# A change to a kernel

A Trainium2 kernel in raw Bass for eight cores. Each change is traced through the code before it is run; then its result is given, and at the end why.

## The inputs

From the reference program:

~~~python
kernel_name = 'mk_seq_preln_d1_jaxref_2048_50e964'
def setup_inputs(seed: int = 0):
    np.random.seed(seed)
    _w = jnp.asarray
    def _L0_attn_setup():
        import jax, jax.numpy as jnp
        import numpy as np
        EPS = 1e-06
        def rms_norm(x, weight):
            xf = x.astype(jnp.float32)
            normed = xf * jax.lax.rsqrt(jnp.mean(xf * xf, axis=-1, keepdims=True) + EPS)
            return normed.astype(x.dtype) * weight
        B, S, E = (2, 4096, 2048)
        H, D, M = (16, 128, 1024)
        key = jax.random.key(seed)
        ks = jax.random.split(key, 8)
        std = 0.02
        return {'query_input': jax.random.normal(ks[0], (B, S, E), dtype=jnp.float32), 'W_in': jax.random.normal(ks[1], (H * D, E), dtype=jnp.float32) * std, 'W_q': jax.random.normal(ks[2], (D, D), dtype=jnp.float32) * std, 'W_k': jax.random.normal(ks[3], (D, D), dtype=jnp.float32) * std, 'W_v': jax.random.normal(ks[4], (D, D), dtype=jnp.float32) * std, 'stored_patterns': jax.random.normal(ks[5], (H, M, D), dtype=jnp.float32) * std, 'norm_query_w': jnp.ones((E,), dtype=jnp.float32), 'norm_retrieved_w': jnp.ones((H * D,), dtype=jnp.float32), 'beta': jnp.asarray(1.0, dtype=jnp.float32)}
    _L0_attn_in = _L0_attn_setup()
    def _L0_ffn_setup():
        import jax, jax.numpy as jnp
        import numpy as np
        HIDDEN = 2048
        INTER = 8192
        B, S = (4, 1024)
        def _qmatmul(x, w_int8, scale):
            y = jnp.einsum('bsh,ho->bso', x, w_int8.astype(x.dtype))
            return y * scale
        key = jax.random.key(seed)
        ks = jax.random.split(key, 7)
        x = jax.random.normal(ks[0], (B, S, HIDDEN), dtype=jnp.float32)
        w_gate = jax.random.randint(ks[1], (HIDDEN, INTER), -128, 128, dtype=jnp.int32).astype(jnp.int8)
        w_up = jax.random.randint(ks[2], (HIDDEN, INTER), -128, 128, dtype=jnp.int32).astype(jnp.int8)
        w_down = jax.random.randint(ks[3], (INTER, HIDDEN), -128, 128, dtype=jnp.int32).astype(jnp.int8)
        s_gate = jax.random.uniform(ks[4], (INTER,), dtype=jnp.float32) * 0.02 + 0.001
        s_up = jax.random.uniform(ks[5], (INTER,), dtype=jnp.float32) * 0.02 + 0.001
        s_down = jax.random.uniform(ks[6], (HIDDEN,), dtype=jnp.float32) * 0.02 + 0.001
        return {'x': x, 'w_gate': w_gate, 'w_up': w_up, 'w_down': w_down, 's_gate': s_gate, 's_up': s_up, 's_down': s_down}
    _L0_ffn_in = _L0_ffn_setup()
    _d = {
        "L0_attn_query_input": _L0_attn_in["query_input"],
        "L0_attn_W_in": _L0_attn_in["W_in"],
        "L0_attn_W_q": _L0_attn_in["W_q"],
        "L0_attn_W_k": _L0_attn_in["W_k"],
        "L0_attn_W_v": _L0_attn_in["W_v"],
        "L0_attn_stored_patterns": _L0_attn_in["stored_patterns"],
        "L0_attn_norm_query_w": _L0_attn_in["norm_query_w"],
        "L0_attn_norm_retrieved_w": _L0_attn_in["norm_retrieved_w"],
        "L0_attn_beta": _L0_attn_in["beta"],
        "L0_ffn_w_gate": _L0_ffn_in["w_gate"],
        "L0_ffn_w_up": _L0_ffn_in["w_up"],
        "L0_ffn_w_down": _L0_ffn_in["w_down"],
        "L0_ffn_s_gate": _L0_ffn_in["s_gate"],
        "L0_ffn_s_up": _L0_ffn_in["s_up"],
        "L0_ffn_s_down": _L0_ffn_in["s_down"],
    }
    _x0 = _d["L0_attn_query_input"]
    _d["L0_attn_query_input"] = jax.random.normal(jax.random.fold_in(jax.random.key(seed), 1), (2, 4096, 2048), dtype=_x0.dtype)
    del _x0
    return _d
~~~

## The kernel

This version passes the check below. Parts that the changes do not touch are left out, as marked.

~~~python
import numpy as np
import ml_dtypes
from contextlib import ExitStack
import concourse.bass as bass
import concourse.mybir as mybir
from concourse.bass_utils import run_bass_kernel_spmd
F32 = mybir.dt.float32
BF16 = mybir.dt.bfloat16
I8 = mybir.dt.int8
I32 = mybir.dt.int32
U8 = mybir.dt.uint8
AF = mybir.ActivationFunctionType
ALU = mybir.AluOpType
NCORE = 8
T = 1024
NT = 8
HT = 512
E = 2048
EC = 16
H = 16
D = 128
M = 1024
MC = 8
II = 8192
IC = 64
NQ = 4
EPS_LN = 1e-5
EPS_RMS = 1e-6
O_KT = 0
O_V = 32768
VW = 130
O_ET = 66048
O_PJ = 82432
O_A = 84480
# ... lines 35 to 48 stand in the diff
        self.n = 0
        self.ops = []
        self.seen = {}
    def wait(self, *toks):
        for tok in toks:
            if tok is None:
                continue
            sem, val = tok
            if self.seen.get(id(sem), 0) >= val:
                continue
            self.seen[id(sem)] = val
            self.ops.append(lambda En, s=sem, v=val: En.wait_ge(s, v))
    def do(self, fn, *toks):
        self.wait(*toks)
        self.ops.append(fn)
    def tick(self, fn, *toks):
        self.wait(*toks)
        self.n += 1
        self.ops.append(lambda En, fn=fn, s=self.sem: fn(En).then_inc(s, 1))
        return (self.sem, self.n)
class Slot:
    def __init__(self, sem):
        self.sem = sem
        self.n = 0
    def dma(self, lane, dst, src, *toks):
        lane.wait(*toks)
        self.n += 16
        lane.ops.append(lambda En, d=dst, s=src, h=self.sem: En.dma_start(out=d, in_=s).then_inc(h, 16))
        return (self.sem, self.n)
def _build_nc():
    nc = bass.Bass("TRN2", target_bir_lowering=False)
    def din(name, shape, dt):
        return nc.dram_tensor(name, shape, dt, kind="ExternalInput").ap()
    x_d = din("x", [NT, 128, E], F32)
    win_d = din("winT", [H, 128, E], F32)
    wq_d = din("wq", [128, 128], F32)
    wk_d = din("wk", [128, 128], F32)
    wvT_d = din("wvT", [128, 128], F32)
    patT_d = din("patT", [H, 128, M], F32)
    nqw_d = din("nqw", [128, EC], F32)
    wr_d = din("wr", [128, E], F32)
    sd_d = din("sd", [128, E], F32)
    sgc_d = din("sgc", [128, IC], F32)
    suc_d = din("suc", [128, IC], F32)
    beta_d = din("beta", [128, 1], F32)
    wg_d = din("wg", [IC, 128, E], I8)
    wu_d = din("wu", [IC, 128, E], I8)
    wd_d = din("wd", [NQ, 16, 128, E], I8)
    id_d = din("ident", [128, 128], BF16)
    out_d = nc.dram_tensor("out", [NT, 128, E], F32, kind="ExternalOutput").ap()
    x1sp_d = nc.dram_tensor("x1sp", [NT, 128, E], F32, kind="ExternalOutput").ap()
    ctx = ExitStack()
    with ctx:
        def sb(name, cols, dt):
            return ctx.enter_context(nc.sbuf_tensor(name, [128, cols], dt))
        AR = sb("arena", ARENA, U8)
        ARb = AR.bitcast(BF16)
        ARf = AR.bitcast(F32)
        ident = sb("ident_s", 128, BF16)
        wq = sb("wq_s", 128, BF16)
        wk = sb("wk_s", 128, BF16)
        wvT = sb("wvT_s", 128, BF16)
        gm = sb("gm_s", 128, BF16)
        nqw = sb("nqw_s", EC, F32)
        sgc = sb("sgc_s", IC, F32)
# ... lines 114 to 126 stand in the diff
        n2 = sb("n2_s", NT, F32)
        nwa = sb("nwa_s", 8, F32)
        nwb = sb("nwb_s", 8, F32)
        nwi = sb("nwi_s", 8, I32)
        def bv(off, n):
            return ARb[:, off // 2: off // 2 + n]
        def fv(off, n):
            return ARf[:, off // 4: off // 4 + n]
        PS = ctx.enter_context(nc.psum_tensor("PS", [128, 4096], F32))
        PSb = PS.bitcast(BF16)
        def sem(name):
            return ctx.enter_context(nc.semaphore(name))
        pe = Lane(sem("pe"))
        act = Lane(sem("act"))
        dve = Lane(sem("dve"))
# ... lines 142 to 147 stand in the diff
        s_pat = [Slot(sem("dp%d" % i)) for i in range(2)]
        s_wr = Slot(sem("dwr"))
# ... lines 150 to 161 stand in the diff
        kT = bv(O_KT, 16384)
        v3 = bv(O_V, H * MC * VW).rearrange("p (g c) -> p g c", c=VW)
        eT = [bv(O_ET + i * 8192, 4096) for i in range(2)]
        pj = [bv(O_PJ + i * 1024, 512) for i in range(2)]
        A = bv(O_A, NT * E)
# ... lines 167 to 190 stand in the diff
            slots += [(0, h), (1, h)]
        slots += [(1, h) for h in range(A_ONLY)]
        NS = len(slots)
        w_heads = []
        w_index = []
        for hf, h in slots:
            if not w_heads or w_heads[-1] != h:
                w_heads.append(h)
            w_index.append(len(w_heads) - 1)
        e_heads = []
        for hf, h in slots:
            if h not in e_heads:
                e_heads.append(h)
        t_w = {}
        w_done = {}
        t_pat = {}
        pat_done = {}
        def load_w(n):
            if n < len(w_heads) and n not in t_w:
                t_w[n] = s_w[n % 4].dma(pool, wb[n % 4], win_d[w_heads[n]], w_done.get(n - 4))
        def load_pat(n):
            if n < H and n not in t_pat:
                t_pat[n] = s_pat[n % 2].dma(pool, patb[n % 2], patT_d[e_heads[n]], pat_done.get(n - 2))
        load_pat(0)
        load_w(0)
        pool.wait(t_x[3])
        load_pat(1)
# ... lines 218 to 248 stand in the diff
        def ln_cols(j, t):
            mv, r, c = mv1[:, 2 * j:2 * j + 2], r1[:, 2 * j:2 * j + 2], c1[:, 4 * j:4 * j + 4]
            t_nb = dve.tick(lambda En: En.tensor_scalar(c[:, 0:1], mv[:, 0:1], r[:, 1:2], -1.0,
                                                        ALU.mult, ALU.mult), t)
            dve.do(lambda En: En.tensor_scalar(c[:, 1:2], mv[:, 0:1], r[:, 0:1], -1.0, ALU.mult, ALU.mult))
            t_c1[j] = dve.tick(lambda En: En.tensor_scalar(c[:, 2:3], r[:, 0:1], 1.0, None, ALU.add))
            return t_nb
        def ln_apply(j, t_nb):
            r, c = r1[:, 2 * j:2 * j + 2], c1[:, 4 * j:4 * j + 4]
            t_nqs[j] = act.tick(lambda En: En.activation(ns[j % 2], xb[j % 4], AF.Identity, bias=c[:, 0:1],
                                                         scale=r[:, 1:2]), t_nb, t_x[j], nsfree[j % 2])
        def transposed(b, src, k0, n, *toks):
            pb = PSb[:, b * 1024: b * 1024 + n * 128]
            pe.wait(*bank_free[b], *toks)
            for i in range(n):
                f = lambda En, i=i: En.transpose(pb[:, i * 128:(i + 1) * 128],
                                                 src[:, (k0 + i) * 128:(k0 + i + 1) * 128], ident[:])
                if i < n - 1:
                    pe.do(f)
# ... lines 268 to 318 stand in the diff
                dst = kT[:, h * M + c * 512: h * M + (c + 1) * 512]
                src = bank(b)
            else:
                for i in range(4):
                    mc = (c - 2) * 4 + i
                    f = lambda En, i=i, mc=mc: En.matmul(bank(b, 128, i * 128), pat[:, mc * 128:(mc + 1) * 128],
                                                         wvT[:], start=True, stop=True)
                    if i < 3:
                        pe.do(f)
                    else:
                        t = pe.tick(f)
                g = h * MC + (c - 2) * 4
                dst = v3[:, g:g + 4, 0:D]
                src = bank(b).rearrange("p (g d) -> p g d", d=D)
            if c == 3:
                pat_done[n] = t
                load_pat(n + 2)
            if eng is act:
                t = act.tick(lambda En: En.activation(dst, src, AF.Copy), t)
            else:
                t = dve.tick(lambda En: En.tensor_copy(dst, src), t)
            bank_free[b] = [t]
            (t_kT if c < 2 else t_v).setdefault(h, []).append(t)
        t_pj = {}
        def proj(s, k0, k1):
            hf, h = slots[s]
            n = w_index[s]
            if k0 == 0:
                pe.wait(t_w[n], *t_nqT[hf], *bank_free[6])
            w = wb[n % 4]
            for ec in range(k0, k1):
                f = lambda En, ec=ec: En.matmul(bank(6), w[:, ec * 128:(ec + 1) * 128], nqT[hf][:, ec, :],
# ... lines 351 to 353 left out
            if k1 == EC:
                t = pe.tick(f)
                if s + 1 == NS or w_index[s + 1] != n:
                    w_done[n] = t
                    load_w(n + 4)
                t_pj[s] = dve.tick(lambda En: En.tensor_copy(pj[s % 2], bank(6)), t)
                bank_free[6] = [t_pj[s]]
        t_exp = {}
        def scores(s, p):
            hf, h = slots[s]
            b = 2 * (p % 2)
            pe.wait(t_pj[s], t_kT[h][p // 2], *bank_free[b], *bank_free[b + 1])
            for i in range(2):
                mc = 2 * p + i
                f = lambda En, i=i, mc=mc: En.matmul(bank(b + i), kT[:, h * M + mc * 128: h * M + (mc + 1) * 128],
                                                     pj[s % 2], start=True, stop=True)
                if i == 0:
                    pe.do(f)
                else:
                    t = pe.tick(f)
            t = act.tick(lambda En: En.activation(eT[s % 2][:, p * 1024:(p + 1) * 1024], bank(b, 1024), AF.Exp), t)
            bank_free[b] = [t]
            bank_free[b + 1] = [t]
            t_exp[s] = t
        t_A = [None, None]
        def values(s, j):
            hf, h = slots[s]
            b = 4 + j // 2
            o = (j % 2) * 132
            if j % 2 == 0:
                pe.wait(*bank_free[b])
            pe.wait(t_exp[s], *t_v[h], t_ones)
            for mc in range(MC):
                f = lambda En, mc=mc: En.matmul(bank(b, 129, o),
                                                eT[s % 2][:, mc * 512 + j * 128: mc * 512 + (j + 1) * 128],
                                                v3[:, h * MC + mc, 0:129], start=(mc == 0), stop=(mc == MC - 1))
                if mc < MC - 1:
                    pe.do(f)
                else:
                    t = pe.tick(f)
# ... lines 394 to 400 stand in the diff
                             t, *(t_nqs if hf else t_nqs[:4]))
                bank_free[b] = [t]
                t_A[hf] = t
# ... lines 404 to 487 stand in the diff
                nxt = e_heads.index(slots[s + 1][1])
            for p in range(4):
                scores(s, p)
# ... lines 491 to 502 stand in the diff
        fuse = bv(O_FUSE, IC * T).rearrange("p (ic t) -> p ic t", t=T)
        items = [(ic, (0,)) for ic in range(N_HALF)] + [(ic, (1,)) for ic in range(N_HALF)]
        items += [(ic, (0, 1)) for ic in range(N_HALF, IC)]
        NI = len(items)
# ... lines 507 to 513 stand in the diff
                return
            ic = items[i][0]
            a, b = (2 * i) % 4, (2 * i) % 4 + 1
            if i < 2:
                n0 = len(w_heads)
                f0 = [w_done[n] for n in range(n0 - 4, n0)]
            else:
                f0 = [up_done[i - 2]]
            t_wg[i] = (s_w[a].dma(pool, wb[a], wg_d[ic], *f0), s_w[b].dma(pool, wb[b], wu_d[ic], *f0))
        load_gu(0)
        load_gu(1)
        def item(i, late=None):
            ic, hfs = items[i]
            nh = len(hfs)
            if nh == 1:
                bg = 2 * (i % 2)
                bu = bg + 1
            else:
                bg = 4 * (i % 2)
                bu = bg + 2
            wg, wu = wb[(2 * i) % 4], wb[(2 * i) % 4 + 1]
            for k, (b0, w) in enumerate(((bg, wg), (bu, wu))):
                pe.wait(t_wg[i][k])
                for n, hf in enumerate(hfs):
                    pe.wait(*bank_free[b0 + n], *t_x1T[hf])
                    for hc in range(EC):
                        f = lambda En, n=n, hf=hf, hc=hc, b0=b0, w=w: En.matmul(
                            bank(b0 + n), w[:, hc * 128:(hc + 1) * 128], x1T[hf][:, hc, :],
                            start=(hc == 0), stop=(hc == EC - 1))
                        if n == nh - 1 and hc == EC - 1:
                            t = pe.tick(f)
                        else:
                            pe.do(f)
                if k == 0:
                    t_g = t
                    if late is not None:
                        late()
                else:
                    t_u = t
            up_done[i] = t_u
            load_gu(i + 2)
# ... lines 555 to 564 stand in the diff
                bank_free[bu + n] = [t]
            t_fuse[ic] = t
        pv_done = [None]
        def tail_values():
            for j in range(4):
                values(NS - 1, j)
            pv_done[0] = (pe.sem, pe.n)
        for i in range(NI):
            if i == 0:
                item(0, tail_values)
            else:
                if i == N_HALF:
                    for _ in side:
                        pass
                    t_gend = (dve.sem, dve.n)
                item(i)
                for _ in range(4):
                    step(side)
        sdt = fv(O_WR, 2048)
        wdb = [bv(O_X + i * 4096, 2048) for i in range(3)] + [bv(O_NQT + i * 4096, 2048) for i in range(5)]
# ... lines 585 to 591 stand in the diff
        wd_done = {}
        def load_wd(g):
            if g < NG and g not in t_wd:
                toks = [wd_done.get(g - 8)]
                if g < 8:
                    toks += g_end if g < 3 else [h_end]
                t_wd[g] = s_wd[g % 8].dma(pool, wdb[g % 8], wd_d[g // 16, g % 16], *toks)
        for g in range(8):
            load_wd(g)
        fb = [bg for bg in range(8)]
        jorder = fb[4:] + fb[:4] if (NI - 1) % 2 == 0 else fb[:4] + fb[4:]
        t_xr = {}
        ep = {}
        t_out = {}
        pairs = [(q, j) for q in range(NQ) for j in jorder]
        def load_xr(k):
            if k < len(pairs):
                q, j = pairs[k]
                t_xr[k] = s_xr[k % 4].dma(act, xr[k % 4], x1sp_d[j][:, q * 512:(q + 1) * 512],
                                          t_spill[j], ep.get(k - 4), h_end)
        for k in range(4):
            load_xr(k)
        def epilogue(k, t):
            q, j = pairs[k]
            o = ob[k % 4]
# ... lines 617 to 623 stand in the diff
        def down(q, g, j, c):
            ic = g * 4 + c
            return lambda En: En.matmul(bank(j), fuse[:, ic, j * 128:(j + 1) * 128],
                                        wdb[(q * 16 + g) % 8][:, c * 512:(c + 1) * 512],
                                        start=(ic == 0), stop=(ic == IC - 1))
        for q in range(NQ):
            for g in range(14):
                pe.wait(t_wd[q * 16 + g], *[t_fuse[g * 4 + c] for c in range(4)])
                for j in jorder:
                    if g == 0:
                        pe.wait(*bank_free[j])
                    for c in range(4):
                        if j == jorder[-1] and c == 3:
                            wd_done[q * 16 + g] = pe.tick(down(q, g, j, c))
                        else:
                            pe.do(down(q, g, j, c))
                load_wd(q * 16 + g + 8)
            pe.wait(t_wd[q * 16 + 14], t_wd[q * 16 + 15], *t_fuse[56:])
            for k, j in enumerate(jorder):
                for g in (14, 15):
                    for c in range(4):
                        if g == 15 and c == 3:
                            t = pe.tick(down(q, g, j, c))
                        else:
                            pe.do(down(q, g, j, c))
                epilogue(q * 8 + k, t)
            wd_done[q * 16 + 14] = t
            wd_done[q * 16 + 15] = t
            load_wd(q * 16 + 22)
            load_wd(q * 16 + 23)
        for k in range(len(pairs) - 4, len(pairs)):
            sp.wait(t_out[k])
# ... lines 656 to 659 left out
        blk.sync(lambda En: [f(En) for f in sp.ops])
# ... lines 661 to 663 left out
def _get_nc():
    if _NC_CACHE[0] is None:
        _NC_CACHE[0] = _build_nc()
    return _NC_CACHE[0]
def _prepare(L0_attn_query_input, L0_attn_W_in, L0_attn_W_q, L0_attn_W_k, L0_attn_W_v,
# ... lines 669 to 674 left out
    B, S, E_ = x.shape
    xt = x.reshape(B * S, E_)
    winT = np.ascontiguousarray(f32(L0_attn_W_in).reshape(H, 128, EC, 128).transpose(0, 3, 2, 1)).reshape(H, 128, E)
    wq = np.ascontiguousarray(f32(L0_attn_W_q))
    wk = np.ascontiguousarray(f32(L0_attn_W_k))
    wvT = np.ascontiguousarray(f32(L0_attn_W_v).T)
    patT = np.ascontiguousarray(f32(L0_attn_stored_patterns).transpose(0, 2, 1))
    nqw = np.ascontiguousarray(f32(L0_attn_norm_query_w).reshape(EC, 128).T)
    wr = np.ascontiguousarray(np.broadcast_to(f32(L0_attn_norm_retrieved_w), (128, E)))
    sd = np.ascontiguousarray(np.broadcast_to(f32(L0_ffn_s_down), (128, E)))
    sgc = np.ascontiguousarray(f32(L0_ffn_s_gate).reshape(IC, 128).T)
    suc = np.ascontiguousarray(f32(L0_ffn_s_up).reshape(IC, 128).T)
    beta = np.ascontiguousarray(np.broadcast_to(f32(L0_attn_beta).reshape(1, 1), (128, 1)))
# ... lines 688 to 690 left out
    wg = np.ascontiguousarray(wg8.reshape(EC, 128, IC, 128).transpose(2, 1, 0, 3)).reshape(IC, 128, E)
    wu = np.ascontiguousarray(wu8.reshape(EC, 128, IC, 128).transpose(2, 1, 0, 3)).reshape(IC, 128, E)
    wd = np.ascontiguousarray(wd8.reshape(16, 4, 128, NQ, 512).transpose(3, 0, 2, 1, 4)).reshape(NQ, 16, 128, E)
    ident = np.eye(128, dtype=ml_dtypes.bfloat16)
    shared = dict(winT=winT, wq=wq, wk=wk, wvT=wvT, patT=patT, nqw=nqw, wr=wr, sd=sd,
                  sgc=sgc, suc=suc, beta=beta, wg=wg, wu=wu, wd=wd, ident=ident)
    in_maps = []
    for c in range(NCORE):
        xs = np.ascontiguousarray(xt[c * T:(c + 1) * T].reshape(NT, 128, E))
        in_maps.append(dict(shared, x=xs))
    return in_maps, (B, S, E_)
def kernel(**inputs):
    in_maps, (B, S, E_) = _prepare(**inputs)
# ... lines 704 to 707 left out
~~~

## The check

Each version is built for the chip and then run in the instruction-level simulator with its race detector on. The run must end, and the outputs must be finite and agree with the reference within bounds. A version can fail by a data race, a semaphore race, a deadlock, NaN or inf, wrong values, a read of memory that it has not written, or a refusal by the build. The simulator fills memory that was never written with NaN and refuses most reads of bytes that still belong to an earlier tile.

## Change 1, to the kernel above

~~~diff
--- before.py
+++ after.py
@@ -35,14 +35,16 @@
 O_NS = 117248
 O_PAT = 125440
 O_FUSE = 0
-O_NQT = 131072
-O_X = 163840
-O_T3 = 180224
-O_WR = 184320
-O_W = 192512
-ARENA = 208896
+O_SG = 131072
+O_NQT = 133632
+O_X = 166400
+O_T3 = 182784
+O_WR = 184832
+O_W = 193024
+ARENA = 209408
 A_ONLY = 8
-N_HALF = 9
+B_START = 2
+N_HALF = 10
 class Lane:
     def __init__(self, sem):
         self.sem = sem
@@ -114,13 +116,14 @@
         suc = sb("suc_s", IC, F32)
         beta = sb("beta_s", 1, F32)
         bsig = sb("bsig_s", 1, F32)
-        rs = sb("rs_s", NT * H, F32)
+        rs = sb("rs_s", 16, F32)
         bns = sb("bns_s", 4 * 24, F32)
         mv1 = sb("mv1_s", NT * 2, F32)
         u1 = sb("u1_s", NT * 2, F32)
         r1 = sb("r1_s", NT * 2, F32)
         c1 = sb("c1_s", NT * 4, F32)
-        ssq = sb("ssq_s", NT, F32)
+        ssq = sb("ssq_s", 2 * NT, F32)
+        ssm = sb("ssm_s", NT, F32)
         rq = sb("rq_s", NT, F32)
         mv2 = sb("mv2_s", NT * 2, F32)
         r2 = sb("r2_s", NT, F32)
@@ -142,6 +145,8 @@
         pool = Lane(sem("pool"))
         sp = Lane(sem("sp"))
         s_const = Slot(sem("dconst"))
+        s_beta = Slot(sem("dbeta"))
+        s_sc = Slot(sem("dsc"))
         s_small = Slot(sem("dsmall"))
         s_x = [Slot(sem("dx%d" % i)) for i in range(4)]
         s_w = [Slot(sem("dw%d" % i)) for i in range(4)]
@@ -150,12 +155,14 @@
         s_spill = [Slot(sem("dsp%d" % i)) for i in range(NT)]
         s_wd = [Slot(sem("dwd%d" % i)) for i in range(8)]
         s_sd = Slot(sem("dsd"))
+        s_xg = [Slot(sem("dxg%d" % i)) for i in range(3)]
         s_xr = [Slot(sem("dxr%d" % i)) for i in range(4)]
         s_out = [Slot(sem("dout%d" % i)) for i in range(4)]
         def bank(b, n=512, at=0):
             return PS[:, b * 512 + at: b * 512 + at + n]
         bank_free = [[] for _ in range(8)]
         xb = [fv(O_X, 2048), fv(O_X + 8192, 2048), fv(O_A + 16384, 2048), fv(O_A + 24576, 2048)]
+        xg = [fv(O_X, 2048), fv(O_X + 8192, 2048), fv(O_PAT, 2048)]
         ns = [bv(O_NS, 2048), bv(O_NS + 4096, 2048)]
         wb = [bv(O_W + i * 4096, 2048) for i in range(4)]
         patb = [bv(O_PAT + i * 2048, 1024) for i in range(2)]
@@ -167,24 +174,17 @@
         A3 = A.rearrange("p (j c) -> p j c", c=E)
         nqT = [bv(O_NQT + hf * 16384, 8192).rearrange("p (ec t) -> p ec t", t=HT) for hf in range(2)]
         x1T = nqT
-        t3 = fv(O_T3, 1024)
+        t3 = fv(O_T3, 512)
         wr = fv(O_WR, 2048)
         t_x = [None] * NT
-        t_x[0] = s_x[0].dma(sp, xb[0], x_d[0])
-        t_x[1] = s_x[1].dma(sp, xb[1], x_d[1])
-        for dst, src in ((ident, id_d), (nqw, nqw_d), (beta, beta_d)):
+        for j in range(4):
+            t_x[j] = s_x[j].dma(sp, xb[j], x_d[j])
+        t_beta = s_beta.dma(act, beta[:], beta_d)
+        for dst, src in ((ident, id_d), (nqw, nqw_d)):
             t_const = s_const.dma(act, dst[:], src)
         for dst, src in ((wk, wk_d), (wq, wq_d), (wvT, wvT_d)):
             t_small = s_small.dma(pool, dst[:], src)
-        t_x[2] = s_x[2].dma(sp, xb[2], x_d[2])
-        t_x[3] = s_x[3].dma(sp, xb[3], x_d[3])
-        for dst, src in ((sgc, sgc_d), (suc, suc_d)):
-            t_const = s_const.dma(act, dst[:], src)
-        t_bsig = act.tick(lambda En: En.activation(bsig[:], beta[:], AF.Sigmoid), t_const)
-        t = pe.tick(lambda En: En.matmul(bank(7, 128), wk[:], wq[:], start=True, stop=True), t_small)
-        t_gm = dve.tick(lambda En: En.tensor_scalar(gm[:], bank(7, 128), bsig[:, 0:1], None, ALU.mult),
-                        t, t_bsig)
-        bank_free[7] = [t_gm]
+        t_bsig = act.tick(lambda En: En.activation(bsig[:], beta[:], AF.Sigmoid), t_beta)
         t_ones = dve.tick(lambda En: En.memset(v3[:, :, D:VW], 1.0))
         slots = [(0, h) for h in range(A_ONLY)]
         for h in range(A_ONLY, H):
@@ -218,31 +218,38 @@
         load_w(1)
         load_w(2)
         load_w(3)
-        def newton(dst, src, n, *toks):
-            ya, yb, yi = nwa[:, 0:n], nwb[:, 0:n], nwi[:, 0:n]
+        def newton(dst, src, n, steps, *toks):
+            yi = nwi[:, 0:n]
             t = dve.tick(lambda En: En.tensor_scalar(yi, src.bitcast(I32), 1, None,
                                                      ALU.logical_shift_right), *toks)
             t = dve.tick(lambda En: En.tensor_scalar(dst.bitcast(I32), yi, -1.0, 1597463007.0,
                                                      ALU.mult, ALU.add), t)
-            for _ in range(3):
+            return newton_steps(dst, src, n, steps, t)
+        def newton_steps(dst, src, n, steps, t):
+            ya, yb = nwa[:, 0:n], nwb[:, 0:n]
+            for _ in range(steps):
                 t = dve.tick(lambda En: En.tensor_tensor(ya, dst, dst, ALU.mult), t)
                 t = dve.tick(lambda En: En.scalar_tensor_tensor(yb, ya, -0.5, src, ALU.mult, ALU.mult), t)
                 t = dve.tick(lambda En: En.scalar_tensor_tensor(dst, yb, 1.5, dst, ALU.add, ALU.mult), t)
             return t
-        def moments(xt, k, mv, *toks):
+        def moments(xt, k, mv, i0, i1, *toks):
             st = bns[:, k * 24:(k + 1) * 24]
             dve.wait(*toks)
-            for i in range(4):
+            for i in range(i0, i1):
                 t = dve.tick(lambda En, i=i: En.bn_stats(st[:, i * 6:(i + 1) * 6],
                                                          xt[:, i * 512:(i + 1) * 512]))
-            return dve.tick(lambda En: En.bn_aggr(mv, st), t)
+            if i1 == 4:
+                t = dve.tick(lambda En: En.bn_aggr(mv, st), t)
+            return t
         t_c1 = [None] * NT
         t_nqs = [None] * NT
         nsfree = [None, None]
         t_nqT = [[], []]
-        def ln_in(j):
+        def ln_in(j, i0=0, i1=4):
             u, mv = u1[:, 2 * j:2 * j + 2], mv1[:, 2 * j:2 * j + 2]
-            t = moments(xb[j % 4], j % 4, mv, t_x[j])
+            t = moments(xb[j % 4], j % 4, mv, i0, i1, t_x[j])
+            if i1 < 4:
+                return None
             dve.do(lambda En: En.tensor_scalar(u[:, 0:1], mv[:, 1:2], EPS_LN, None, ALU.add), t)
             return dve.tick(lambda En: En.tensor_scalar(u[:, 1:2], mv[:, 1:2], 1.0 + EPS_RMS,
                                                         EPS_RMS * EPS_LN, ALU.mult, ALU.add), t)
@@ -268,51 +275,90 @@
                 else:
                     t = pe.tick(f)
             return pb.rearrange("p (k t) -> p k t", t=128), t
-        def nqT_part(j, k0, n, b):
+        def nqT_part(j, k0, n, b, eng=dve):
             pb, t = transposed(b, ns[j % 2], k0, n, t_nqs[j], t_const)
             if k0 + n == EC:
                 nsfree[j % 2] = t
             hf, o = j // 4, (j % 4) * 128
-            w3 = nqw[:, k0:k0 + n].unsqueeze(2).to_broadcast([128, n, 128])
-            t = dve.tick(lambda En: En.tensor_tensor(nqT[hf][:, k0:k0 + n, o:o + 128], pb, w3, ALU.mult),
-                         t, t_const)
+            if eng is dve:
+                w3 = nqw[:, k0:k0 + n].unsqueeze(2).to_broadcast([128, n, 128])
+                t = dve.tick(lambda En: En.tensor_tensor(nqT[hf][:, k0:k0 + n, o:o + 128], pb, w3, ALU.mult),
+                             t, t_const)
+            else:
+                act.wait(t)
+                for i in range(n):
+                    t = act.tick(lambda En, i=i: En.activation(nqT[hf][:, k0 + i, o:o + 128], pb[:, i, :], AF.Identity,
+                                                               scale=nqw[:, k0 + i:k0 + i + 1]))
             bank_free[b] = [t]
             t_nqT[hf].append(t)
-        for j in range(4):
-            u, r = u1[:, 2 * j:2 * j + 2], r1[:, 2 * j:2 * j + 2]
-            t = ln_in(j)
-            t = dve.tick(lambda En, u=u: En.reciprocal(u, u), t)
-            t = act.tick(lambda En, u=u, r=r: En.sqrt(r, u), t)
-            t_nb = ln_cols(j, t)
-            ln_apply(j, t_nb)
-            if j >= 1:
-                nqT_part(j - 1, 0, 8, 2 * ((j - 1) % 2))
-                nqT_part(j - 1, 8, 8, 2 * ((j - 1) % 2) + 1)
-        nqT_part(3, 0, 8, 2)
-        nqT_part(3, 8, 8, 3)
-        for j in range(4, NT):
-            t_x[j] = s_x[j % 4].dma(sp, xb[j % 4], x_d[j], t_nqs[j - 4], t_w[1])
-        t_wr = s_wr.dma(sp, wr, wr_d)
-        def rows_b():
-            for jj in (4, 6):
+        def first_rows():
+            t_s = [None] * 4
+            for j in range(4):
+                u, r = u1[:, 2 * j:2 * j + 2], r1[:, 2 * j:2 * j + 2]
+                t = ln_in(j)
+                t = dve.tick(lambda En, u=u: En.reciprocal(u, u), t)
+                t_s[j] = act.tick(lambda En, u=u, r=r: En.sqrt(r, u), t)
+                if j >= 1:
+                    nqT_part(j - 1, 0, 8, 2 * ((j - 1) % 2))
+                t_nb = ln_cols(j, t_s[j])
+                ln_apply(j, t_nb)
+                if j >= 1:
+                    nqT_part(j - 1, 8, 8, 2 * ((j - 1) % 2) + 1, act)
+                if j == 1:
+                    t = pe.tick(lambda En: En.matmul(bank(7, 128), wk[:], wq[:], start=True, stop=True), t_small)
+                    tg[0] = dve.tick(lambda En: En.tensor_scalar(gm[:], bank(7, 128), bsig[:, 0:1], None, ALU.mult),
+                                     t, t_bsig)
+                    bank_free[7] = [tg[0]]
+                if j == 2:
+                    kv(0, 0, act, 4)
+                    kv(0, 1, act, 5)
+            nqT_part(3, 0, 8, 2)
+            nqT_part(3, 8, 8, 3, act)
+            kv(0, 2, dve, 6)
+            kv(0, 3, dve, 7)
+        def second_rows():
+            jobs = {}
+            def at(s, p, f):
+                jobs.setdefault((s, p), []).append(f)
+            tk = {}
+            def nw(jj, part):
+                d, u = r1[:, 2 * jj:2 * jj + 4], u1[:, 2 * jj:2 * jj + 4]
+                if part == 0:
+                    tk[jj] = newton(d, u, 4, 1, tk[jj + 1])
+                else:
+                    t = newton_steps(d, u, 4, 2, tk[jj])
+                    for j in (jj, jj + 1):
+                        tk[j] = ln_cols(j, t)
+            def stats(j, i0, i1):
+                tk[j] = ln_in(j, i0, i1)
+            for k, jj in ((0, 4), (1, 6)):
+                s0 = B_START + 2 * k if k == 0 else B_START + 1
                 for j in (jj, jj + 1):
-                    t = ln_in(j)
-                    yield
-                t = newton(r1[:, 2 * jj:2 * jj + 4], u1[:, 2 * jj:2 * jj + 4], 4, t)
-                for j in (jj, jj + 1):
-                    ln_apply(j, ln_cols(j, t))
-                yield
-                for j in (jj, jj + 1):
-                    yield
-                    nqT_part(j, 0, 8, 7)
-                    yield
-                    nqT_part(j, 8, 8, 7)
+                    for i in (0, 2):
+                        if k == 0:
+                            s, p = s0, 2 * (j - jj) + i // 2
+                        else:
+                            s, p = (s0, 2 + i // 2) if j == jj else (s0 + 1, i // 2)
+                        at(s, p, lambda j=j, i=i: stats(j, i, i + 2))
+            at(B_START + 1, 0, lambda: nw(4, 0))
+            at(B_START + 1, 1, lambda: nw(4, 1))
+            at(B_START + 1, 1, lambda: ln_apply(4, tk[4]))
+            at(B_START + 1, 3, lambda: ln_apply(5, tk[5]))
+            at(B_START + 3, 0, lambda: nw(6, 0))
+            at(B_START + 3, 1, lambda: nw(6, 1))
+            at(B_START + 3, 1, lambda: ln_apply(6, tk[6]))
+            at(B_START + 4, 0, lambda: ln_apply(7, tk[7]))
+            for i, j in enumerate(range(4, NT)):
+                at(B_START + 2 + i, 2, lambda j=j: nqT_part(j, 0, 8, 6))
+                at(B_START + 2 + i, 3, lambda j=j: nqT_part(j, 8, 8, 6))
+            return jobs
         t_kT = {}
+        tg = [None]
         t_v = {}
         def kv(n, c, eng, b=7):
             h = e_heads[n]
             pat = patb[n % 2]
-            pe.wait(t_pat[n], t_gm, *bank_free[b])
+            pe.wait(t_pat[n], tg[0], *bank_free[b])
             if c < 2:
                 t = pe.tick(lambda En: En.matmul(bank(b), gm[:], pat[:, c * 512:(c + 1) * 512],
                                                  start=True, stop=True))
@@ -394,7 +440,8 @@
             if j % 2 == 1:
                 u3 = bank(b, 264).rearrange("p (j c) -> p j c", c=132)
                 j0 = hf * 4 + j - 1
-                r = rs[:, h * NT + j0: h * NT + j0 + 2]
+                i0 = 4 * (s % 4) + j - 1
+                r = rs[:, i0:i0 + 2]
                 t = dve.tick(lambda En: En.reciprocal(r, u3[:, :, 128]), t)
                 t = dve.tick(lambda En: En.tensor_tensor(A3[:, j0:j0 + 2, h * 128:(h + 1) * 128], u3[:, :, 0:128],
                                                          r.unsqueeze(2).to_broadcast([128, 2, 128]), ALU.mult),
@@ -404,84 +451,106 @@
         t_spill = [None] * NT
         t_x1T = [[], []]
         t_x1n = [None] * NT
+        def load_x(j, *toks):
+            t_x[j] = s_xg[j % 3].dma(sp, xg[j % 3], x_d[j], *toks)
+        def squares(j, c, *toks):
+            n = 1024
+            t = act.tick(lambda En: En.activation(ns[j % 2][:, 0:n], A3[:, j, c * n:(c + 1) * n], AF.Square,
+                                                  accum_out=ssq[:, 2 * j + c:2 * j + c + 1]), nsfree[j % 2], *toks)
+            nsfree[j % 2] = t
+            t_ssq[(j, c)] = t
+        t_ssq = {}
+        def x1T_part(hf, j, k0, b):
+            pb, t = transposed(b, ns[j % 2], k0, 8, t_x1n[j])
+            if k0 == 8:
+                nsfree[j % 2] = t
+            o = (j % 4) * 128
+            t = dve.tick(lambda En: En.tensor_copy(x1T[hf][:, k0:k0 + 8, o:o + 128], pb), t)
+            bank_free[b] = [t]
+            t_x1T[hf].append(t)
         def rows_g(hf, banks):
-            js = [hf * 4 + i for i in range(4)]
-            j0 = js[0]
-            for j in js:
-                if j < j0 + 2:
-                    t_x[j] = s_x[j % 2].dma(sp, xb[j % 2], x_d[j], t_nqs[NT - 1],
-                                            t_spill[j - 2] if j >= 2 else None, t_x1n[j - 2] if j >= 2 else None)
-                t_ssq = act.tick(lambda En, j=j: En.activation(ns[j % 2], A3[:, j, :], AF.Square,
-                                                               accum_out=ssq[:, j:j + 1]),
-                                 t_A[hf], nsfree[j % 2])
-                nsfree[j % 2] = t_ssq
-                if j % 2 == 1:
-                    yield
-            q = rq[:, j0:j0 + 4]
-            t = dve.tick(lambda En: En.tensor_scalar(ssq[:, j0:j0 + 4], ssq[:, j0:j0 + 4], 1.0 / E, EPS_RMS,
-                                                     ALU.mult, ALU.add), t_ssq)
-            t_rq = newton(q, ssq[:, j0:j0 + 4], 4, t)
+            j0 = hf * 4
+            js = [j0 + i for i in range(4)]
+            for c in (0, 1):
+                for j in js:
+                    if (j, c) not in t_ssq:
+                        squares(j, c, t_A[hf])
+                        if j % 2 == 1:
+                            yield
+            q, m = rq[:, j0:j0 + 4], ssm[:, j0:j0 + 4]
+            s2 = ssq[:, 2 * j0:2 * j0 + 8].rearrange("p (j c) -> p j c", c=2)
+            t = dve.tick(lambda En: En.tensor_tensor(m, s2[:, :, 0], s2[:, :, 1], ALU.add),
+                         *[t_ssq[(j, c)] for j in js for c in (0, 1)])
+            t = dve.tick(lambda En: En.tensor_scalar(m, m, 1.0 / E, EPS_RMS, ALU.mult, ALU.add), t)
+            t_rq = newton(q, m, 4, 3, t)
             yield
+            late = []
+            def some(n):
+                for _ in range(min(n, len(late))):
+                    f = late.pop(0)
+                    if f is not None:
+                        f()
             for jj in (j0, j0 + 2):
                 pair = (jj, jj + 1)
                 for j in pair:
-                    x = xb[j % 2]
+                    x = xg[j % 3]
                     c = c1[:, 4 * j:4 * j + 4]
-                    t = dve.tick(lambda En, x=x, c=c: En.tensor_scalar(x, x, c[:, 2:3], c[:, 1:2], ALU.mult, ALU.add),
-                                 t_x[j], t_c1[j], t_rq)
-                    for hh in range(2):
-                        cs = slice(hh * 1024, (hh + 1) * 1024)
-                        t = dve.tick(lambda En, cs=cs, j=j: En.scalar_tensor_tensor(t3, A3[:, j, cs], rq[:, j:j + 1],
-                                                                               wr[:, cs], ALU.mult, ALU.mult),
-                                     t, t_wr)
-                        t = dve.tick(lambda En, cs=cs, x=x: En.tensor_tensor(x[:, cs], x[:, cs], t3, ALU.add), t)
-                        if hh == 0:
+                    dve.wait(t_x[j], t_c1[j], t_rq)
+                    for hh in range(4):
+                        cs = slice(hh * 512, (hh + 1) * 512)
+                        t = dve.tick(lambda En, cs=cs, j=j: En.scalar_tensor_tensor(
+                            t3, A3[:, j, cs], rq[:, j:j + 1], wr[:, cs], ALU.mult, ALU.mult), t, t_wr)
+                        t = dve.tick(lambda En, cs=cs, x=x, c=c: En.scalar_tensor_tensor(
+                            x[:, cs], x[:, cs], c[:, 2:3], t3, ALU.mult, ALU.add), t)
+                        if hh % 2 == 1:
+                            some(1)
                             yield
                     t_spill[j] = s_spill[j].dma(sp, x1sp_d[j], x, t)
-                    yield
-                    t = moments(x, j % 4, mv2[:, 2 * j:2 * j + 2], t)
+                    t = moments(x, j % 4, mv2[:, 2 * j:2 * j + 2], 0, 4, t)
+                    some(1)
                     yield
                 m2 = mv2[:, 2 * jj:2 * jj + 4].rearrange("p (j k) -> p j k", k=2)
                 u = u1[:, 2 * jj:2 * jj + 2]
                 t = dve.tick(lambda En, u=u, m2=m2: En.tensor_scalar(u, m2[:, :, 1], EPS_LN, None, ALU.add), t)
-                t = newton(r2[:, jj:jj + 2], u, 2, t)
+                t = newton(r2[:, jj:jj + 2], u, 2, 3, t)
                 t = dve.tick(lambda En, jj=jj, m2=m2: En.scalar_tensor_tensor(n2[:, jj:jj + 2], m2[:, :, 0], -1.0,
                                                                 r2[:, jj:jj + 2], ALU.mult, ALU.mult), t)
+                some(8)
                 for j in pair:
-                    t_x1n[j] = act.tick(lambda En, j=j: En.activation(ns[j % 2], xb[j % 2], AF.Identity,
+                    t_x1n[j] = act.tick(lambda En, j=j: En.activation(ns[j % 2], xg[j % 3], AF.Identity,
                                                                       bias=n2[:, j:j + 1], scale=r2[:, j:j + 1]),
                                         t, nsfree[j % 2])
-                    if j + 2 < j0 + 4:
-                        t_x[j + 2] = s_x[j % 2].dma(sp, xb[j % 2], x_d[j + 2], t_spill[j], t_x1n[j])
+                    if j + 3 < NT:
+                        load_x(j + 3, t_spill[j], t_x1n[j])
+                    yield
+                late.append(None)
+                for j in pair:
+                    for k0 in (0, 8):
+                        late.append(lambda j=j, k0=k0: x1T_part(hf, j, k0, banks[(k0 // 8) % len(banks)]))
+            yield
+            while late:
+                some(1)
                 yield
-                for j in pair:
-                    yield
-                    for k0 in (0, 8):
-                        b = banks[(k0 // 8) % len(banks)]
-                        pb, t = transposed(b, ns[j % 2], k0, 8, t_x1n[j])
-                        if k0 == 8:
-                            nsfree[j % 2] = t
-                        o = (j % 4) * 128
-                        t = dve.tick(lambda En, k0=k0, pb=pb, o=o: En.tensor_copy(
-                            x1T[hf][:, k0:k0 + 8, o:o + 128], pb), t)
-                        bank_free[b] = [t]
-                        t_x1T[hf].append(t)
-                        if k0 == 0:
-                            yield
         def step(gen):
             if gen is not None:
                 next(gen, None)
-        for c in range(4):
-            kv(0, c, act, 4 + c)
+        first_rows()
+        for j in range(4, NT):
+            t_x[j] = s_x[j % 4].dma(sp, xb[j % 4], x_d[j], t_nqs[j - 4], t_w[1])
+        t_wr = s_wr.dma(sp, wr, wr_d)
+        for dst, src in ((sgc, sgc_d), (suc, suc_d)):
+            t_sc = s_sc.dma(sp, dst[:], src)
         proj(0, 0, EC)
-        side = rows_b()
+        jobs = second_rows()
+        side = None
         for s in range(NS):
             hf, h = slots[s]
-            if s == A_ONLY:
-                for _ in side:
-                    pass
-                side = None
+            if s == NS - 2 * A_ONLY:
+                for j in range(4):
+                    jobs[(s + j, 0)] = [lambda j=j, t=t_A[0]: squares(j, 0, t)]
             if s == NS - A_ONLY:
+                for j in range(3):
+                    load_x(j, t_nqs[NT - 1], pat_done[H - 1])
                 side = rows_g(0, [7])
             nxt = None
             if s + 1 < NS and slots[s + 1][0] == 0:
@@ -491,12 +560,12 @@
                 if s + 1 < NS and p < 2:
                     proj(s + 1, 8 * p, 8 * p + 8)
                 if nxt is not None:
-                    kv(nxt, p, dve)
+                    kv(nxt, p, act if p % 2 else dve)
                 if s > 0:
                     values(s - 1, p)
+                for f in jobs.get((s, p), ()):
+                    f()
                 step(side)
-                if s >= NS - A_ONLY:
-                    step(side)
         for _ in side:
             pass
         side = rows_g(1, [6, 7])
@@ -507,7 +576,7 @@
         t_wg = {}
         up_done = {}
         t_fuse = [None] * IC
-        sgs = [bv(O_ET, 1024), bv(O_ET + 2048, 1024), bv(O_T3, 1024), bv(O_T3 + 2048, 1024)]
+        sgs = [bv(O_ET, 1024), bv(O_ET + 2048, 1024), bv(O_T3, 1024), bv(O_SG, 1024)]
         sg_free = [None] * 4
         def load_gu(i):
             if i >= NI:
@@ -555,10 +624,10 @@
             z = (i % 2) if i < 2 * N_HALF + 4 else 2 + i % 2
             sg = sgs[z][:, 0:512 * nh]
             t_s = act.tick(lambda En: En.activation(sg, bank(bg, 512 * nh), AF.Silu, scale=sgc[:, ic:ic + 1]),
-                           t_g, sg_free[z], pv_done[0])
+                           t_g, t_sc, sg_free[z], pv_done[0])
             c0 = hfs[0] * 512
             t = dve.tick(lambda En: En.scalar_tensor_tensor(fuse[:, ic, c0:c0 + 512 * nh], bank(bu, 512 * nh),
-                                                            suc[:, ic:ic + 1], sg, ALU.mult, ALU.mult), t_u, t_s)
+                                                            suc[:, ic:ic + 1], sg, ALU.mult, ALU.mult), t_u, t_s, t_sc)
             sg_free[z] = t
             for n in range(nh):
                 bank_free[bg + n] = [t_s]
@@ -585,7 +654,7 @@
         xr = [fv(O_NQT + 20480 + i * 2048, 512) for i in range(4)]
         ob = [fv(O_X + 12288, 512), fv(O_X + 14336, 512), fv(O_NQT + 28672, 512), fv(O_NQT + 30720, 512)]
         h_end = up_done[NI - 1]
-        g_end = [t_x1n[NT - 1], t_x1n[NT - 2], t_spill[NT - 1], t_spill[NT - 2]]
+        g_end = t_x1n[5:] + t_spill[5:]
         t_sd = s_sd.dma(sp, sdt, sd_d, t_gend)
         NG = NQ * 16
         t_wd = {}
@@ -617,7 +686,8 @@
             t = dve.tick(lambda En: En.tensor_tensor(o, bank(j), sdt[:, q * 512:(q + 1) * 512], ALU.mult),
                          t, t_sd, t_out.get(k - 4), h_end, *g_end)
             bank_free[j] = [t]
-            t = dve.tick(lambda En: En.tensor_tensor(o, o, xr[k % 4], ALU.add), t, t_xr[k])
+            t = dve.tick(lambda En: En.scalar_tensor_tensor(o, xr[k % 4], c1[:, 4 * j + 1:4 * j + 2], o, ALU.add, ALU.add),
+                         t, t_xr[k])
             ep[k] = t
             t_out[k] = s_out[k % 4].dma(sp, out_d[j][:, q * 512:(q + 1) * 512], o, t)
             load_xr(k + 4)
~~~

### Trace

1. Hunks in order.
- Constants: `O_SG = 131072`, NQT/X/T3/WR/W move, `ARENA` 208896 to 209408, `N_HALF` 10.
- `rs` has 16 columns, `ssq` 16, `ssm` is new.
- Semaphores `s_beta`, `s_sc`, `s_xg[3]` are new.
- `xg` has three tiles, the third at `O_PAT`. `t3` is halved.
- Start loads are reordered and gm moves into `first_rows`.
- `newton` and `moments` are split. `nqT_part` may use ACT.
- `second_rows` is a job table, with transposes in bank 6.
- `rs` is indexed by `s % 4`.
- `rows_g` has split squares, 512-column pieces and deferred transposes.
- The slot loop gets jobs, and kv alternates DVE and ACT.
- `sgs[3]` moves to `O_SG`. Items wait on `t_sc`.
- `g_end` is widened. The epilogue adds `c1`.

2. Space. Arena 209408; ident, wq, wk, wvT, gm 1280; nqw 64; sgc and suc 512; beta and bsig 8; rs 64; bns 384; mv1, u1, r1 192; c1 128; ssq 64; ssm 32; rq 32; mv2 64; r2 and n2 64; nwa, nwb, nwi 96. The sum is 212392 bytes, against about 208 KiB. Padding the two 4-byte tensors to 32 adds 56. It fits.

3. `first_rows`. For j=1, DVE does ln_in(1), reciprocal, the copy of nqT_part(0,0), then ln_cols(1). ACT does sqrt(1), ln_apply(1), then eight scaled copies from bank 1. Does ACT read `nqw` before its DMA lands? ACT waits on the PE tick, and PE waited `t_const` (32, both loads) in `transposed`. Ordered. gm is computed at j=1 in bank 7, before `kv(0,0,act,4)` at j=2 waits `tg[0]`. Banks 0 to 3 serve transposes and 4 to 7 serve kv. Every token names an earlier emission, so the lanes cannot form a cycle.

4. `second_rows`, B_START=2. Stats of row 4 are at (2,0),(2,1), row 5 at (2,2),(2,3), row 6 at (3,2),(3,3), row 7 at (4,0),(4,1). nw(4) is at (3,0),(3,1), nw(6) at (5,0),(5,1), so `tk[5]` and `tk[7]` exist. One plus two Newton steps make the former three. ln_apply runs at (3,1), (3,3), (5,1), (6,0). nqT_part of rows 4 to 7 runs in slots 4 to 7 at p=2,3. Is ns[0] free for row 6? nqT_part(4,8) at (4,3) sets `nsfree[0]` before (5,1). Row 7 likewise follows (5,3).

5. Bank 6: can a transpose land in an open projection? proj occupies p=0,1 and ends with `bank_free[6] = [t_pj[s]]`. The transposes at p=2,3 wait on that, and the next proj waits on their copies. The first hf=1 slot is 9, projected at s=8, after (7,3). Closed.

6. `rs`: `i0` is 0 or 2 plus 4*(s%4), at most 14, so columns 14,15 fit. Reuse comes four slots later on DVE, after many waited ticks. kv on bank 7 waits `bank_free[7]` across both engines, and `t_kT` keeps its order c=0, c=1.

7. Squares. NS=32. At s=16 to 19, columns 0..1023 of rows 0..3 hold heads 0..7, written before s=9, and `t_A[0]` covers them. The c=1 half starts at s=24, after values of slot 22 were emitted at s=23. For hf=1 the generator starts after `tail_values`. `m` waits on all eight tokens.

8. Arithmetic. x now becomes x*c2 + t3, without the per-row constant c[:,1]. The second norm subtracts the mean, so x1n and the variance are unchanged. The epilogue restores `c1[:, 4*j+1]` with add, add. `out` is right.

9. Deferred transposes. After pair (0,1), late holds None and four calls. During pair (2,3) they run one by one, and `some(8)` empties the rest before x1n[2] rewrites ns[0]. `while late` empties the last pair. x1T[0] overwrites nqT[0] only after its last projection, since the copy waits on a later PE transpose.

10. `xg` tiles are 8192 bytes. xg[2] spans 125440 to 133632: patb, unused bytes, and all of O_SG. Rows 2 and 5 use it. The load of row 2 waits `pat_done[H - 1]`, which is set by then. Row 5 waits `t_spill[2], t_x1n[2]`. Rows 3, 4, 6, 7 reuse xg[0] and xg[1] with matching waits.

11. Who writes xg[2]'s bytes after row 5? sgs[3] is 131072 to 133120. With N_HALF=10, z is 2+i%2 from i=24, so ACT first writes sgs[3] at i=25. Fuse chunk 61 spans 124928 to 126976, written by DVE at item 71, and chunks 62 and 63 follow it. Row 5's readers are DVE moments, ACT x1n[5], and the DMA `t_spill[5] = s_spill[5].dma(sp, x1sp_d[j], x, t)`.

12. Is the spill's completion waited on before i=25? ACT waits `t_g, t_sc, sg_free[z], pv_done[0]`. sg_free[3] is None then. `load_x(j + 3, t_spill[j], ...)` for j=5 would be row 8 and is skipped by `if j + 3 < NT`. The weight loads of items wait only on `up_done` or `w_done`. The drain at i=10 takes a DVE tick, which is no wait on the spill's own semaphore. The first waits on t_spill[5] are `g_end` and `load_xr`, both emitted after the last item.

13. Is there an indirect order? load_x(7) goes on the same sp queue after spill 5, and DVE waits on it before ACT's x1n[7]. The Trainium skill's page "DMA: Bandwidth & Descriptors" says that within one queue of one SDMA engine a later descriptor's completion shows that an earlier one has finished reading, though not writing. Both DMAs span 128 partitions on 16 engines, so on the chip the read is probably over. The same page also says that the ordering a kernel author has is the completion semaphore. By semaphores, spill 5's read of 131072..133120 and ACT's write at i=25 are unordered. Whether the detector credits the queue order is not shown.

14. Remaining places. t3 and sgs[2] are both 2048 bytes at O_T3, and ACT's wait for x1n[7] follows the last t3 read. wdb[0..2] and ob lie in xg[0], xg[1], covered by `g_end`. The early fuse chunks 0..9 lie over kT heads 0..9, whose scores PE finished before item 0.

15. Weighing. Space, banks, deadlock, slots and arithmetic all close. One overlap stays open: sgs[3], and later fuse chunks 61 to 63, over a tile whose spill nothing waits for by semaphore before these writes. A detector that orders by semaphores should report it as a data race. The in-queue reading order leaves a real chance that it is not reported. The forecast is a data race on xg[2], with moderate confidence.

Verdict before the run: it fails with a data race (chance of passing: 42 in 100).

### Result

The version passed the check. It also gave the right result on a Trainium2 chip.

## Why change 1 passed

A near version failed with a data race:

~~~text
RaceCondition: Single-core race (core 0)
WRITE(arena) without proper synchronization with prior op READ(arena) which is DVE instruction #289, but this WRITE is only synchronized with DVE instructions through #288.
Prior Instruction I-10324 : DVE TensorScalarPtr out=[dt.float32@arena_set+41600:[[52352, 128], [1, 512]]] in=[dt.float32@arena_set+41600:[[52352, 128], [1, 512]], dt.float32@c1_s_set+2:[[32, 128], [1, 1]], dt.float32@arena_set+45696:[[52352, 128], [1, 512]]] op0=AluOpType.mult reverse0=False op1=AluOpType.add reverse1=False apply_transpose=False is_tensor_scalar_addr=False is_scalar_tensor_tensor=True is_tensor_tensor_scan=False negate_second_output=False  update:S[dve]++1
[cut]
~~~

From that version to this one:

~~~diff
--- before.py
+++ after.py
@@ -500,5 +500,5 @@
                         cs = slice(hh * 512, (hh + 1) * 512)
                         t = dve.tick(lambda En, cs=cs, j=j: En.scalar_tensor_tensor(
-                            t3, A3[:, j, cs], rq[:, j:j + 1], wr[:, cs], ALU.mult, ALU.mult), t_wr)
+                            t3, A3[:, j, cs], rq[:, j:j + 1], wr[:, cs], ALU.mult, ALU.mult), t, t_wr)
                         t = dve.tick(lambda En, cs=cs, x=x, c=c: En.scalar_tensor_tensor(
                             x[:, cs], x[:, cs], c[:, 2:3], t3, ALU.mult, ALU.add), t)
~~~

The place that the near version shows to be breakable is the single tile `t3 = fv(O_T3, 512)`. Each row now passes through it four times: one DVE instruction writes it and the next reads it. The following pass may write it only after that read has finished. The `t` in `ALU.mult, ALU.mult), t, t_wr)` makes that wait, because `t` is then the tick of the previous reader. At a new row, `t` comes from `moments`, at the first row of a half from the `tensor_scalar` on `m` ahead of `newton`, or, at the first row of a second pair, from the `n2` instruction after `newton`, later in the same waited chain.

The near version waited only on `t_wr`. Its message names DVE #289, which reads float offset 45696, byte 182784, or `O_T3`. Its x operand at 41600 is byte 166400, `xg[0]`, and `c1_s_set+2` is row 0, so this is the first pass. The WRITE is not printed, but the one line that differs changes only the wait of the `t3` write, so it is the next pass's `t3` write. It is synchronized only through #288, the first `t3` write, on which #289 waited. The deciding rule comes from the message: DVE program order does not count as synchronization. The skill page on VectorE warns only of same-engine reads after writes; whether this write-after-read would harm a chip was not run.

The row 5 spill against `sgs[3]` also raised no report.

The trace in hindsight. Step 13 found the likely answer and step 15 set it aside. Spill 5 and `load_x(7)` are both issued on `sp`, in that order, and both span 128 partitions. The DMA page says a later descriptor's completion means an earlier one in that queue has finished reading. DVE waits on `t_x[7]` before the work that leads to `t_x1n[7]`, which precedes ACT's write at item 25. Only spill 5's read matters for that overwrite. Step 15 leaned towards a detector that ignores this path; the pass does not show whether it credits it or misses the pair, so this part stays likely.

No step tested `t3` between passes. Step 14 compared it only with `sgs[2]`, although `t, t_wr` and the next line's `t` show the chain.

Step 9 is slightly off: pair (2,3) makes six `some(1)` calls, and `late` holds five entries, so `some(8)` finds nothing left there.

Step 14 places all of `ob` in `xg[0]` and `xg[1]`. Only `ob[0]` and `ob[1]` lie there, in `xg[1]`; `ob[2]` and `ob[3]` lie in the `O_NQT` region, where the epilogue's wait on `h_end` covers them.

To carry over. When a scratch tile is shrunk and reused more often, check that each rewrite waits on the previous reader's tick, even on the same engine. For a tile read by a DMA, ask whether a later waited DMA on the same queue and engines already shows that the read is over.
